# A change to a kernel

A Trainium2 kernel in Tile for eight cores. Each change is traced through the code before it is run; then its result is given, and at the end why.

## The inputs

From the reference program:

~~~python
kernel_name = 'mk_prb_d2_jaxref_r4_8b3d3a'
~~~

The reference program's inputs, by name, type and shape, before any split over the cores:

~~~text
L0_attn_x: bfloat16 [8, 1024, 256]
L0_attn_Wq: bfloat16 [256, 256]
L0_attn_Wk: bfloat16 [256, 256]
L0_attn_Wv: bfloat16 [256, 256]
L0_attn_Wo: bfloat16 [256, 256]
L0_ffn_W_gate: bfloat16 [256, 8]
L0_ffn_b_gate: bfloat16 [8]
L0_ffn_W1: bfloat16 [8, 256, 256]
L0_ffn_b1: bfloat16 [8, 256]
L0_ffn_W2: bfloat16 [8, 256, 256]
L0_ffn_b2: bfloat16 [8, 256]
L1_attn_Wq: bfloat16 [256, 256]
L1_attn_Wk: bfloat16 [256, 256]
L1_attn_Wv: bfloat16 [256, 256]
L1_attn_Wo: bfloat16 [256, 256]
L1_attn_bo: bfloat16 [256]
L1_ffn_We: bfloat16 [8, 256, 256]
L1_ffn_be: bfloat16 [8, 256]
L1_ffn_Wg: bfloat16 [256, 8]
L1_ffn_bg: bfloat16 [8]
~~~

## The kernel

This version passes the check below.

~~~python
from concourse import mybir, bass
AF = mybir.ActivationFunctionType
ALU = mybir.AluOpType
bf = mybir.dt.bfloat16
f32 = mybir.dt.float32
u32 = mybir.dt.uint32
NO_SYNC = mybir.DependencyInfo(mybir.DependencyClass.NoSync, mybir.DependencyReason.DATA)
def input_shard_spec():
    return {"L0_attn_x": (("core_a", "core_b", "hbm"), None, None)}
class K:
    def __init__(self, tc, ins, out):
        self.tc, self.nc, self.ins, self.out = tc, tc.nc, ins, out
    def consts(self):
        nc, cp = self.nc, self.cp
        ident = self.ident = cp.tile([128, 128], bf, name="ident")
        nc.gpsimd.memset(ident[:], 1.0)
        nc.gpsimd.affine_select(ident[:], ident[:], pattern=[[-1, 128]], compare_op=ALU.is_equal, fill=0.0, base=0, channel_multiplier=1)
        par = cp.tile([128, 4], f32, name="par")
        self.even = cp.tile([128, 1], f32, name="even")
        self.odd = cp.tile([128, 1], f32, name="odd")
        nc.gpsimd.memset(par[:], 1.0)
        nc.gpsimd.affine_select(par[:], par[:], pattern=[[-32, 4]], compare_op=ALU.is_ge, fill=0.0, base=0, channel_multiplier=1)
        nc.gpsimd.affine_select(par[:], par[:], pattern=[[32, 4]], compare_op=ALU.is_ge, fill=0.0, base=15, channel_multiplier=-1)
        nc.vector.reduce_sum(self.even[:], par[:], axis=mybir.AxisListType.X)
        nc.vector.tensor_scalar(self.odd[:], self.even[:], -1.0, 1.0, op0=ALU.mult, op1=ALU.add)
        self.mhalf = cp.tile([128, 4], f32, name="mhalf")
        nc.gpsimd.memset(self.mhalf[:], -0.5)
        self.iota = cp.tile([128, 8], f32, name="iota")
        self.V = []
        for l in range(2):
            v = cp.tile([128, 8, 16, 17], bf, name=f"V{l}")
            self.V.append(v)
        nc.gpsimd.memset(self.V[0][:, :, :, 16:17], 1.0)
        self.wpad = []
        for l in range(2):
            w = cp.tile([128, 4, 128], bf, name=f"wpad{l}")
            self.wpad.append(w)
    def load(self):
        nc, cp, ins = self.nc, self.cp, self.ins
        self.x = []
        xv = ins["L0_attn_x"][0].rearrange("(i p) d -> p i d", p=128)
        for g in range(2):
            self.x.append(cp.tile([128, 4, 256], bf, name=f"x{g}"))
        stage = self.ep.tile([128, 32, 256], bf, name="stage", tag="ev1")
        self.raw = {}
        def attn_w(l, i, n, eng):
            t = stage[:, 8 * l + 2 * i:8 * l + 2 * i + 2, :]
            eng.dma_start(out=t, in_=ins[f"L{l}_attn_{n}"][:, :].rearrange("(a p) m -> p a m", p=128))
            self.raw[n, l] = t
        nc.sync.dma_start(out=self.x[0][:, 0:2, :], in_=xv[:, 0:2, :])
        nc.scalar.dma_start(out=self.x[0][:, 2:4, :], in_=xv[:, 2:4, :])
        attn_w(0, 0, "Wq", nc.sync)
        attn_w(0, 1, "Wk", nc.scalar)
        attn_w(0, 2, "Wv", nc.sync)
        nc.scalar.dma_start(out=self.x[1][:], in_=xv[:, 4:8, :])
        self.Wg, self.bg = [], []
        self.brow = []
        for l in range(2):
            self.Wg.append(cp.tile([128, 2, 8], bf, name=f"Wg{l}"))
            self.bg.append(cp.tile([128, 8], bf, name=f"bg{l}"))
            self.brow.append(cp.tile([128, 256], bf, name=f"brow{l}"))
        self.b1 = cp.tile([128, 8, 2], bf, name="b1")
        self.b2 = cp.tile([8, 256], bf, name="b2")
        self.W1 = cp.tile([128, 8, 2, 256], bf, name="W1")
        self.W2 = cp.tile([128, 8, 2, 256], bf, name="W2")
        self.We = cp.tile([128, 8, 2, 256], bf, name="We")
        self.bpad = stage[:, 16:24, :].rearrange("p e (a c) -> p e a c", c=128)
        def gate_w(l, wn, bn):
            nc.sync.dma_start(out=self.Wg[l][:], in_=ins[wn][:, :].rearrange("(a p) e -> p a e", p=128))
            nc.sync.dma_start(out=self.bg[l][:], in_=ins[bn][:].partition_broadcast(128))
        def big(t, n):
            v = ins[n][:, :, :].rearrange("e (a p) h -> p e a h", p=128)
            for q in range(4):
                nc.sync.dma_start(out=t[:, 2 * q:2 * q + 2], in_=v[:, 2 * q:2 * q + 2])
        gate_w(0, "L0_ffn_W_gate", "L0_ffn_b_gate")
        big(self.W1, "L0_ffn_W1")
        nc.sync.dma_start(out=self.b1[:], in_=ins["L0_ffn_b1"][:, :].rearrange("e (a p) -> p e a", p=128))
        nc.sync.dma_start(out=self.b2[:], in_=ins["L0_ffn_b2"][:, :])
        attn_w(0, 3, "Wo", nc.sync)
        big(self.W2, "L0_ffn_W2")
        for i, n in enumerate(("Wq", "Wk", "Wv", "Wo")):
            attn_w(1, i, n, nc.sync)
        gate_w(1, "L1_ffn_Wg", "L1_ffn_bg")
        big(self.We, "L1_ffn_We")
    def late_consts(self):
        nc = self.nc
        for l in range(2):
            nc.gpsimd.memset(self.wpad[l][:], 0.0)
            nc.gpsimd.memset(self.wpad[l][:, :, 8:9], 1.0)
            nc.gpsimd.memset(self.brow[l][:], 0.0)
        nc.sync.dma_start(out=self.brow[1][0:8, :], in_=self.ins["L1_ffn_be"][:, :])
        nc.sync.dma_start(out=self.brow[1][8:9, :], in_=self.ins["L1_attn_bo"][:].unsqueeze(0))
        for e in range(8):
            nc.gpsimd.memset(self.iota[:, e:e + 1], float(e))
        nc.gpsimd.memset(self.V[1][:, :, :, 16:17], 1.0)
        nc.gpsimd.memset(self.bpad, 0.0)
        for e in range(8):
            nc.gpsimd.tensor_copy(self.bpad[:, e, :, e:e + 1], self.b1[:, e, :].unsqueeze(2))
        self.nb1 = self.cp.tile([128, 8, 2], f32, name="nb1")
        nc.vector.tensor_scalar(self.nb1[:], self.b1[:], -1.0, None, op0=ALU.mult)
    def gtile(self, shape, dt, name):
        return self.gp.tile(shape, dt, name=name, tag="g")
    def transpose_weights(self, l, names, evac):
        nc = self.nc
        for n in names:
            raw = self.raw[n, l]
            ps = self.gtile([128, 2, 256], bf, "wT_ps")
            for mb in range(2):
                for nb in range(2):
                    nc.tensor.transpose(ps[:, mb, nb * 128:(nb + 1) * 128], raw[:, nb, mb * 128:(mb + 1) * 128], self.ident[:])
            t = self.cp.tile([128, 2, 256], bf, name=f"{n}T{l}")
            evac(t[:], ps[:])
            self.WT[n, l] = t
            yield 0.4
    def bias_prep(self):
        nc = self.nc
        bp = self.bpad
        ps = self.gtile([128, 256], f32, "b2ps")
        for e in range(8):
            for hb in range(2):
                nc.tensor.matmul(ps[:], bp[:, e, hb, :], self.W2[:, e, hb, :], start=(e + hb == 0), stop=(e == 7 and hb == 1))
        nc.vector.tensor_tensor(self.brow[0][0:8, :], ps[0:8, :], self.b2[:], op=ALU.add)
        yield 0.9
    def ln_proj(self, l, g):
        nc = self.nc
        src = self.x[g] if l == 0 else self.r[0, g]
        st = self.sp.tile([128, 4, 6], f32, name="st")
        mv = self.sp.tile([128, 4, 2], f32, name="mv")
        ve = self.sp.tile([128, 4], f32, name="ve")
        rs = self.sp.tile([128, 4], f32, name="rs")
        xn = self.wp.tile([128, 4, 256], bf, name="xn")
        for i in range(4):
            nc.vector.bn_stats(st[:, i, :], src[:, i, :])
            nc.vector.bn_aggr(mv[:, i, :], st[:, i, :])
        yield 1.0
        nc.vector.tensor_scalar(ve[:], mv[:, :, 1], 1e-5, None, op0=ALU.add)
        nc.gpsimd.tensor_tensor(rs[:], ve[:], self.mhalf[:], op=ALU.pow)
        ps = self.gtile([128, 2, 512], bf, "xT_ps")
        for i in range(4):
            nc.vector.tensor_scalar(xn[:, i, :], src[:, i, :], mv[:, i, 0:1], rs[:, i:i + 1], op0=ALU.subtract, op1=ALU.mult)
            for h in range(2):
                nc.tensor.transpose(ps[:, h, i * 128:(i + 1) * 128], xn[:, i, h * 128:(h + 1) * 128], self.ident[:])
        xT = self.xp.tile([128, 2, 512], bf, name="xT")
        nc.vector.tensor_copy(xT[:], ps[:])
        self.xT[l, g] = xT
        yield 1.0
        for f in range(2):
            fs = slice(f * 128, (f + 1) * 128)
            pq = self.gtile([128, 512], f32, "pq")
            for mb in range(2):
                nc.tensor.matmul(pq[:], self.WT["Wq", l][:, mb, fs], xT[:, mb, :], start=(mb == 0), stop=(mb == 1))
            for par, msk in ((0, self.even), (1, self.odd)):
                q = self.qp.tile([128, 512], bf, name="q")
                nc.vector.tensor_scalar(q[:], pq[:], msk[:], None, op0=ALU.mult)
                self.Q[l, g, f, par] = q
            pk = self.gtile([128, 512], f32, "pk")
            for mb in range(2):
                nc.tensor.matmul(pk[:], self.WT["Wk", l][:, mb, fs], xT[:, mb, :], start=(mb == 0), stop=(mb == 1))
            k = self.kp.tile([128, 512], bf, name="k")
            if l == 0 and g == 0:
                nc.scalar.copy(k[:], pk[:])
            else:
                nc.vector.tensor_copy(k[:], pk[:])
            self.Kt[l, g, f] = k
            yield 1.6
        for i2 in range(2):
            pv = self.gtile([128, 2, 256], f32, "pv")
            for j in range(2):
                i = 2 * i2 + j
                for mb in range(2):
                    nc.tensor.matmul(pv[:, j, :], xT[:, mb, i * 128:(i + 1) * 128], self.WT["Wv", l][:, mb, :], start=(mb == 0), stop=(mb == 1))
            t = 4 * g + 2 * i2
            nc.vector.tensor_copy(self.V[l][:, t:t + 2, :, 0:16], pv[:].rearrange("p j (h d) -> p j h d", d=16))
            yield 0.6
    def batches(self, g):
        diag = [[(p, 0, 0, 0, 512)] for p in (0, 1)]
        diag += [[(p, 1, 128, 0, 384), (p, 3, 384, 384, 128)] for p in (0, 1)]
        diag += [[(0, 2, 256, 0, 256), (1, 2, 256, 256, 256)]]
        full = []
        if g == 1:
            full = [[(p, kb, 0, 0, 512)] for kb in range(4) for p in (0, 1)]
        return [(b, 0, False) for b in full] + [(b, 4 * g, True) for b in diag]
    def attn(self, l, g):
        tc, nc = self.tc, self.nc
        osb = self.op.tile([128, 4, 256], bf, name="osb")
        for f in range(2):
            where = {}
            for b, kb0, diag in self.batches(g):
                S = [self.Sp.tile([128, 2, 512], f32, name="S") for _ in range(2)]
                mms = []
                for (par, kb, q0, c0, w) in b:
                    kbt = kb0 + kb
                    for r in (2, 3, 0, 1):
                        rr = slice(32 * r, 32 * r + 32)
                        m = nc.tensor.matmul(S[r // 2][:, r % 2, c0:c0 + w],
                                             self.Kt[l, kbt // 4, f][rr, (kbt % 4) * 128:(kbt % 4 + 1) * 128],
                                             self.Q[l, g, f, par][rr, q0:q0 + w], start=True, stop=True,
                                             tile_position=(32 * r, 0))
                        if mms:
                            tc.add_manual_dep(m.ins, mms[-1].ins.name, NO_SYNC, reason="keep the row tiles together")
                        mms.append(m)
                P = []
                for s in range(2):
                    p = self.pp.tile([128, 2, 512], bf, name="P")
                    nc.scalar.activation(p[:], S[s][:], AF.Exp, scale=0.25)
                    if diag:
                        cols = sorted(c0 for (_, _, _, c0, _) in b)
                        if len(cols) == 1:
                            ap = p[:, :, 0:128]
                            pat = [[0, 2], [1, 128]]
                        else:
                            ap = p[:].rearrange("p r (c w) -> p r c w", w=128)[:, :, 0:cols[1] // 128 + 1:cols[1] // 128, :]
                            pat = [[0, 2], [0, 2], [1, 128]]
                        nc.gpsimd.affine_select(ap, ap, pattern=pat, compare_op=ALU.is_ge, fill=0.0, base=0, channel_multiplier=-1)
                    P.append(p)
                for (par, kb, q0, c0, w) in b:
                    where[par, kb0 + kb] = (P, c0, q0)
                self.fill(self.credit)
            for h2 in range(2):
                O = self.gtile([128, 2, 8, 17], f32, "O")
                first = True
                for qi in range(2):
                    qt = 2 * h2 + qi
                    nk = 4 * g + qt + 1
                    for kb in reversed(range(nk)):
                        for hh in range(8):
                            r, par = hh // 2, hh % 2
                            P, c0, q0 = where[par, kb]
                            col = c0 + qt * 128 - q0
                            nc.tensor.matmul(O[:, qi, hh, :], P[r // 2][:, r % 2, col:col + 128], self.V[l][:, kb, 8 * f + hh, :],
                                             start=first, stop=(kb == 0), skip_group_check=True)
                            first = False
                la = self.lall[:, l, g, f, h2]
                rl = self.sp.tile([128, 2, 8], f32, name="rl")
                nc.vector.tensor_scalar(la, O[:, :, :, 16], 1e-12, None, op0=ALU.max)
                nc.vector.reciprocal(rl[:], la)
                nc.vector.tensor_tensor(osb[:, 2 * h2:2 * h2 + 2, f * 128:(f + 1) * 128].rearrange("p q (h d) -> p q h d", d=16),
                                        O[:, :, :, 0:16], rl[:].unsqueeze(3).to_broadcast([128, 2, 8, 16]), op=ALU.mult)
        self.osb[l, g] = osb
    def gate(self, l, g):
        nc = self.nc
        xT = self.xT[l, g]
        ps = self.gtile([128, 4, 8], f32, "lg_ps")
        for i in range(4):
            for mb in range(2):
                nc.tensor.matmul(ps[:, i, :], xT[:, mb, i * 128:(i + 1) * 128], self.Wg[l][:, mb, :], start=(mb == 0), stop=(mb == 1))
        lg = self.sp.tile([128, 4, 8], f32, name="lg")
        nc.vector.tensor_tensor(lg[:], ps[:], self.bg[l][:].unsqueeze(1).to_broadcast([128, 4, 8]), op=ALU.add)
        mx = self.sp.tile([128, 4, 8], f32, name="mx")
        ix = self.sp.tile([128, 4, 8], u32, name="ix")
        for i in range(4):
            nc.vector.max(mx[:, i, :], lg[:, i, :])
            nc.vector.max_index(ix[:, i, :], mx[:, i, :], lg[:, i, :])
        yield 0.5
        ixf = self.sp.tile([128, 4, 2], f32, name="ixf")
        nc.vector.tensor_copy(ixf[:], ix[:, :, 0:2])
        if l == 0:
            gv = mx
        else:
            gv = self.sp.tile([128, 4, 2], f32, name="gv")
            d = self.sp.tile([128, 4], f32, name="d")
            ed = self.sp.tile([128, 4], f32, name="ed")
            nc.vector.tensor_tensor(d[:], mx[:, :, 1], mx[:, :, 0], op=ALU.subtract)
            nc.scalar.activation(ed[:], d[:], AF.Exp)
            nc.vector.tensor_scalar(d[:], ed[:], 1.0, None, op0=ALU.add)
            nc.vector.reciprocal(gv[:, :, 0], d[:])
            nc.vector.tensor_tensor(gv[:, :, 1], gv[:, :, 0], ed[:], op=ALU.mult)
        wa = self.sp.tile([128, 4, 8], f32, name="wa")
        wb = self.sp.tile([128, 4, 8], f32, name="wb")
        for i in range(4):
            nc.vector.tensor_scalar(wa[:, i, :], self.iota[:], ixf[:, i, 0:1], gv[:, i, 0:1], op0=ALU.is_equal, op1=ALU.mult)
            nc.vector.tensor_scalar(wb[:, i, :], self.iota[:], ixf[:, i, 1:2], gv[:, i, 1:2], op0=ALU.is_equal, op1=ALU.mult)
        yield 0.7
        wpad = self.wpad[l]
        nc.vector.tensor_tensor(wpad[:, :, 0:8], wa[:], wb[:], op=ALU.add)
        pt = self.gtile([128, 4, 128], bf, "wT2_ps")
        for i in range(4):
            nc.tensor.transpose(pt[:, i, :], wpad[:, i, :], self.ident[:])
        wT = self.wp.tile([128, 512], bf, name="wT")
        nc.vector.tensor_copy(wT[:], pt[:].rearrange("p i t -> p (i t)"))
        dr = self.drp.tile([8, 512], bf, name=f"wd{l}{g}")
        nc.sync.dma_start(out=dr[:, :], in_=wT[0:8, :])
        wbc = self.bp.tile([128, 8, 512], bf, name="wbc")
        nc.sync.dma_start(out=wbc[:], in_=dr[:, :].partition_broadcast(128))
        self.wT[l, g], self.wbc[l, g] = wT, wbc
        yield 0.4
    def moe(self, l, g):
        nc = self.nc
        xT, wT, wbc = self.xT[l, g], self.wT[l, g], self.wbc[l, g]
        hs = self.hp.tile([128, 8, 2, 512], bf, name="hs")
        for e in range(8):
            if l == 0:
                for hb in range(2):
                    ph = self.gtile([128, 512], f32, "ph")
                    for mb in range(2):
                        nc.tensor.matmul(ph[:], self.W1[:, e, mb, hb * 128:(hb + 1) * 128], xT[:, mb, :], start=(mb == 0), stop=(mb == 1))
                    nc.vector.scalar_tensor_tensor(hs[:, e, hb, :], ph[:], self.nb1[:, e, hb:hb + 1], wbc[:, e, :], op0=ALU.max, op1=ALU.mult)
                    yield 0.7
            else:
                nc.vector.tensor_tensor(hs[:, e], xT[:], wbc[:, e, :].unsqueeze(1).to_broadcast([128, 2, 512]), op=ALU.mult)
                yield 0.5
        W = self.W2 if l == 0 else self.We
        src = self.x[g] if l == 0 else self.r[0, g]
        r = self.rp.tile([128, 4, 256], f32, name="r")
        for i in range(4):
            ts = slice(i * 128, (i + 1) * 128)
            py = self.gtile([128, 256], f32, "py")
            nc.tensor.matmul(py[:], wT[:, ts], self.brow[l][:], start=True, stop=False)
            for e in range(8):
                for hb in range(2):
                    nc.tensor.matmul(py[:], hs[:, e, hb, ts], W[:, e, hb, :], start=False, stop=(e == 7 and hb == 1))
                if e == 3:
                    yield 1.0
            nc.vector.tensor_tensor(r[:, i, :], py[:], src[:, i, :], op=ALU.add)
            yield 1.0
        self.r[l, g] = r
    def fin(self, l, g):
        nc = self.nc
        osb, r = self.osb[l, g], self.r[l, g]
        if l == 1:
            ob = self.obp.tile([128, 4, 256], bf, name="ob")
        for i2 in range(2):
            pt = self.gtile([128, 2, 2, 128], bf, "oT_ps")
            for j in range(2):
                for h in range(2):
                    nc.tensor.transpose(pt[:, j, h, :], osb[:, 2 * i2 + j, h * 128:(h + 1) * 128], self.ident[:])
            oT = self.wp.tile([128, 2, 2, 128], bf, name="oT")
            nc.vector.tensor_copy(oT[:], pt[:])
            po = self.gtile([128, 2, 256], f32, "po")
            for j in range(2):
                for h in range(2):
                    nc.tensor.matmul(po[:, j, :], oT[:, j, h, :], self.WT["Wo", l][:, h, :], start=(h == 0), stop=(h == 1))
            dst = r if l == 0 else ob
            nc.vector.tensor_tensor(dst[:, 2 * i2:2 * i2 + 2, :], po[:], r[:, 2 * i2:2 * i2 + 2, :], op=ALU.add)
            yield 0.6
        if l == 1:
            self.ob[g] = ob
    def gather(self):
        tc, nc = self.tc, self.nc
        ev = [self.drp.tile([8, 128, 4, 256], bf, name="ev0"), self.ep.tile([128, 8, 4, 256], bf, name="ev1")]
        pats = ["R p i d -> S R p i d", "R p i d -> S p R i d"]
        with tc.collective(replica_groups=[list(range(8))], shared_outs=[e[:] for e in ev], sems=2) as cc:
            incs = [cc.remote_dma_broadcast_einops(ev[g][:], self.ob[g][:], remote_sem=cc.sems[g], repeat=pats[g]) for g in range(2)]
            for g in range(2):
                cc.wait_inc(cc.sems[g], incs[g], acquire=[ev[g][:]])
        for r in range(8):
            for g in range(2):
                src = ev[0][r] if g == 0 else ev[1][:, r]
                (nc.sync if r % 2 else nc.scalar).dma_start(out=self.out[r, 512 * g:512 * g + 512, :].rearrange("(i p) d -> p i d", p=128), in_=src)
    def add(self, name, gen):
        self.queue.append((name, gen))
    def fill(self, cost):
        self.bank = min(self.bank + cost, 3.0)
        while self.queue and self.bank > 0:
            name, gen = self.queue[0]
            try:
                self.bank -= next(gen)
            except StopIteration:
                self.queue.pop(0)
    def need(self, name):
        while any(n == name for n, _ in self.queue):
            n, gen = self.queue[0]
            for _ in gen:
                pass
            self.queue.pop(0)
    def run(self):
        from contextlib import ExitStack
        tc, nc = self.tc, self.nc
        with ExitStack() as es:
            pool = lambda n, b: es.enter_context(tc.sbuf_pool(name=n, bufs=b))
            self.cp, self.sp, self.wp = pool("const", 1), pool("small", 2), pool("work", 2)
            self.xp, self.qp, self.kp = pool("xT", 3), pool("q", 8), pool("k", 8)
            self.pp, self.op = pool("P", 32), pool("osb", 2)
            self.bp, self.hp, self.rp = pool("wbc", 1), pool("hs", 1), pool("r", 3)
            self.ep, self.obp = pool("ev", 1), pool("ob", 2)
            self.drp = es.enter_context(tc.tile_pool(name="dr", bufs=1, space=bass.MemoryType.DRAM))
            self.Sp = es.enter_context(tc.psum_pool(name="S", bufs=3))
            self.gp = es.enter_context(tc.psum_pool(name="g", bufs=2))
            self.WT, self.xT, self.Q, self.Kt = {}, {}, {}, {}
            self.osb, self.wT, self.wbc, self.r, self.ob = {}, {}, {}, {}, {}
            self.queue, self.bank, self.credit = [], 0.0, 0.9
            self.load()
            self.consts()
            self.lall = self.cp.tile([128, 2, 2, 2, 2, 2, 8], f32, name="lall")
            ve = lambda o, i: nc.vector.tensor_copy(o, i)
            self.add("wT", self.transpose_weights(0, ("Wq", "Wk", "Wv"), lambda o, i: nc.scalar.copy(o, i)))
            self.add("p00", self.ln_proj(0, 0))
            self.need("p00")
            self.late_consts()
            self.add("p01", self.ln_proj(0, 1))
            self.add("g00", self.gate(0, 0))
            self.add("bias", self.bias_prep())
            self.add("m00", self.moe(0, 0))
            self.attn(0, 0)
            self.need("p01")
            self.add("wT", self.transpose_weights(0, ("Wo",), ve))
            self.add("f00", self.fin(0, 0))
            self.add("wT", self.transpose_weights(1, ("Wq", "Wk", "Wv", "Wo"), ve))
            self.add("p10", self.ln_proj(1, 0))
            self.add("g01", self.gate(0, 1))
            self.add("m01", self.moe(0, 1))
            self.attn(0, 1)
            self.need("p10")
            self.add("f01", self.fin(0, 1))
            self.add("p11", self.ln_proj(1, 1))
            self.add("g10", self.gate(1, 0))
            self.attn(1, 0)
            self.need("p11")
            self.add("m10", self.moe(1, 0))
            self.add("f10", self.fin(1, 0))
            self.add("g11", self.gate(1, 1))
            self.add("m11", self.moe(1, 1))
            self.attn(1, 1)
            self.add("f11", self.fin(1, 1))
            self.need("f11")
            self.gather()
def kernel(tc, ins, outs):
    K(tc, ins, outs[0]).run()
~~~

## The check

Each version is built for the chip and then run in the instruction-level simulator with its race detector on. The run must end, and the outputs must be finite and agree with the reference within bounds. A version can fail by a data race, a semaphore race, a deadlock, NaN or inf, wrong values, a read of memory that it has not written, or a refusal by the build. The simulator fills memory that was never written with NaN and refuses most reads of bytes that still belong to an earlier tile. Tile gives a tile its slot at its first write; tiles of one tag take their slots in the order in which the code first writes them, while other ready work may be reordered; a deadlock over slots is found when the kernel is built.

## Change 1, to the kernel above

~~~diff
--- before.py
+++ after.py
@@ -41,7 +41,7 @@
         xv = ins["L0_attn_x"][0].rearrange("(i p) d -> p i d", p=128)
         for g in range(2):
             self.x.append(cp.tile([128, 4, 256], bf, name=f"x{g}"))
-        stage = self.ep.tile([128, 32, 256], bf, name="stage", tag="ev1")
+        stage = self.stp.tile([128, 32, 256], bf, name="stage")
         self.raw = {}
         def attn_w(l, i, n, eng):
             t = stage[:, 8 * l + 2 * i:8 * l + 2 * i + 2, :]
@@ -96,6 +96,7 @@
         nc.gpsimd.memset(self.bpad, 0.0)
         for e in range(8):
             nc.gpsimd.tensor_copy(self.bpad[:, e, :, e:e + 1], self.b1[:, e, :].unsqueeze(2))
+        yield 0.1
         self.nb1 = self.cp.tile([128, 8, 2], f32, name="nb1")
         nc.vector.tensor_scalar(self.nb1[:], self.b1[:], -1.0, None, op0=ALU.mult)
     def gtile(self, shape, dt, name):
@@ -121,122 +122,131 @@
                 nc.tensor.matmul(ps[:], bp[:, e, hb, :], self.W2[:, e, hb, :], start=(e + hb == 0), stop=(e == 7 and hb == 1))
         nc.vector.tensor_tensor(self.brow[0][0:8, :], ps[0:8, :], self.b2[:], op=ALU.add)
         yield 0.9
-    def ln_proj(self, l, g):
-        nc = self.nc
+    def ln_proj(self, l, h):
+        nc = self.nc
+        g, o = h // 2, 2 * (h % 2)
+        first = l == 0 and h == 0
         src = self.x[g] if l == 0 else self.r[0, g]
-        st = self.sp.tile([128, 4, 6], f32, name="st")
-        mv = self.sp.tile([128, 4, 2], f32, name="mv")
-        ve = self.sp.tile([128, 4], f32, name="ve")
-        rs = self.sp.tile([128, 4], f32, name="rs")
-        xn = self.wp.tile([128, 4, 256], bf, name="xn")
-        for i in range(4):
-            nc.vector.bn_stats(st[:, i, :], src[:, i, :])
+        st = self.sp.tile([128, 2, 6], f32, name="st")
+        mv = self.sp.tile([128, 2, 2], f32, name="mv")
+        ve = self.sp.tile([128, 2], f32, name="ve")
+        rs = self.sp.tile([128, 2], f32, name="rs")
+        xn = self.wp.tile([128, 2, 256], bf, name="xn")
+        for i in range(2):
+            nc.vector.bn_stats(st[:, i, :], src[:, o + i, :])
             nc.vector.bn_aggr(mv[:, i, :], st[:, i, :])
+        nc.vector.tensor_scalar(ve[:], mv[:, :, 1], 1e-5, None, op0=ALU.add)
+        nc.gpsimd.tensor_tensor(rs[:], ve[:], self.mhalf[:, 0:2], op=ALU.pow)
+        for i in range(2):
+            nc.vector.tensor_scalar(xn[:, i, :], src[:, o + i, :], mv[:, i, 0:1], rs[:, i:i + 1], op0=ALU.subtract, op1=ALU.mult)
         yield 1.0
-        nc.vector.tensor_scalar(ve[:], mv[:, :, 1], 1e-5, None, op0=ALU.add)
-        nc.gpsimd.tensor_tensor(rs[:], ve[:], self.mhalf[:], op=ALU.pow)
-        ps = self.gtile([128, 2, 512], bf, "xT_ps")
-        for i in range(4):
-            nc.vector.tensor_scalar(xn[:, i, :], src[:, i, :], mv[:, i, 0:1], rs[:, i:i + 1], op0=ALU.subtract, op1=ALU.mult)
-            for h in range(2):
-                nc.tensor.transpose(ps[:, h, i * 128:(i + 1) * 128], xn[:, i, h * 128:(h + 1) * 128], self.ident[:])
-        xT = self.xp.tile([128, 2, 512], bf, name="xT")
-        nc.vector.tensor_copy(xT[:], ps[:])
-        self.xT[l, g] = xT
-        yield 1.0
+        ps = self.gtile([128, 2, 256], bf, "xT_ps")
+        for i in range(2):
+            for c in range(2):
+                nc.tensor.transpose(ps[:, c, i * 128:(i + 1) * 128], xn[:, i, c * 128:(c + 1) * 128], self.ident[:])
+        if h % 2 == 0:
+            self.xT[l, g] = self.xp.tile([128, 2, 512], bf, name="xT")
+        xT = self.xT[l, g][:, :, o * 128:(o + 2) * 128]
+        nc.vector.tensor_copy(xT, ps[:])
+        yield 0.6
         for f in range(2):
             fs = slice(f * 128, (f + 1) * 128)
-            pq = self.gtile([128, 512], f32, "pq")
+            pqk = self.gtile([128, 2, 256], f32, "pqk")
+            for j, n in enumerate(("Wq", "Wk")):
+                for mb in range(2):
+                    nc.tensor.matmul(pqk[:, j, :], self.WT[n, l][:, mb, fs], xT[:, mb, :], start=(mb == 0), stop=(mb == 1))
+            q = self.qp.tile([128, 2, 256], bf, name="q")
+            k = self.kp.tile([128, 256], bf, name="k")
+            for par, msk in ((0, self.even), (1, self.odd)):
+                nc.vector.tensor_scalar(q[:, par, :], pqk[:, 0, :], msk[:], None, op0=ALU.mult)
+            if first:
+                nc.scalar.copy(k[:], pqk[:, 1, :])
+            else:
+                nc.vector.tensor_copy(k[:], pqk[:, 1, :])
+            self.Q[l, h, f], self.Kt[l, h, f] = q, k
+            yield 1.1
+        pv = self.gtile([128, 2, 256], f32, "pv")
+        for j in range(2):
             for mb in range(2):
-                nc.tensor.matmul(pq[:], self.WT["Wq", l][:, mb, fs], xT[:, mb, :], start=(mb == 0), stop=(mb == 1))
-            for par, msk in ((0, self.even), (1, self.odd)):
-                q = self.qp.tile([128, 512], bf, name="q")
-                nc.vector.tensor_scalar(q[:], pq[:], msk[:], None, op0=ALU.mult)
-                self.Q[l, g, f, par] = q
-            pk = self.gtile([128, 512], f32, "pk")
-            for mb in range(2):
-                nc.tensor.matmul(pk[:], self.WT["Wk", l][:, mb, fs], xT[:, mb, :], start=(mb == 0), stop=(mb == 1))
-            k = self.kp.tile([128, 512], bf, name="k")
-            if l == 0 and g == 0:
-                nc.scalar.copy(k[:], pk[:])
-            else:
-                nc.vector.tensor_copy(k[:], pk[:])
-            self.Kt[l, g, f] = k
-            yield 1.6
-        for i2 in range(2):
-            pv = self.gtile([128, 2, 256], f32, "pv")
-            for j in range(2):
-                i = 2 * i2 + j
-                for mb in range(2):
-                    nc.tensor.matmul(pv[:, j, :], xT[:, mb, i * 128:(i + 1) * 128], self.WT["Wv", l][:, mb, :], start=(mb == 0), stop=(mb == 1))
-            t = 4 * g + 2 * i2
-            nc.vector.tensor_copy(self.V[l][:, t:t + 2, :, 0:16], pv[:].rearrange("p j (h d) -> p j h d", d=16))
-            yield 0.6
-    def batches(self, g):
-        diag = [[(p, 0, 0, 0, 512)] for p in (0, 1)]
-        diag += [[(p, 1, 128, 0, 384), (p, 3, 384, 384, 128)] for p in (0, 1)]
-        diag += [[(0, 2, 256, 0, 256), (1, 2, 256, 256, 256)]]
-        full = []
-        if g == 1:
-            full = [[(p, kb, 0, 0, 512)] for kb in range(4) for p in (0, 1)]
-        return [(b, 0, False) for b in full] + [(b, 4 * g, True) for b in diag]
-    def attn(self, l, g):
-        tc, nc = self.tc, self.nc
-        osb = self.op.tile([128, 4, 256], bf, name="osb")
-        for f in range(2):
-            where = {}
-            for b, kb0, diag in self.batches(g):
-                S = [self.Sp.tile([128, 2, 512], f32, name="S") for _ in range(2)]
-                mms = []
-                for (par, kb, q0, c0, w) in b:
-                    kbt = kb0 + kb
-                    for r in (2, 3, 0, 1):
-                        rr = slice(32 * r, 32 * r + 32)
-                        m = nc.tensor.matmul(S[r // 2][:, r % 2, c0:c0 + w],
-                                             self.Kt[l, kbt // 4, f][rr, (kbt % 4) * 128:(kbt % 4 + 1) * 128],
-                                             self.Q[l, g, f, par][rr, q0:q0 + w], start=True, stop=True,
-                                             tile_position=(32 * r, 0))
-                        if mms:
-                            tc.add_manual_dep(m.ins, mms[-1].ins.name, NO_SYNC, reason="keep the row tiles together")
-                        mms.append(m)
-                P = []
-                for s in range(2):
-                    p = self.pp.tile([128, 2, 512], bf, name="P")
-                    nc.scalar.activation(p[:], S[s][:], AF.Exp, scale=0.25)
-                    if diag:
-                        cols = sorted(c0 for (_, _, _, c0, _) in b)
-                        if len(cols) == 1:
-                            ap = p[:, :, 0:128]
-                            pat = [[0, 2], [1, 128]]
-                        else:
-                            ap = p[:].rearrange("p r (c w) -> p r c w", w=128)[:, :, 0:cols[1] // 128 + 1:cols[1] // 128, :]
-                            pat = [[0, 2], [0, 2], [1, 128]]
-                        nc.gpsimd.affine_select(ap, ap, pattern=pat, compare_op=ALU.is_ge, fill=0.0, base=0, channel_multiplier=-1)
-                    P.append(p)
-                for (par, kb, q0, c0, w) in b:
-                    where[par, kb0 + kb] = (P, c0, q0)
-                self.fill(self.credit)
-            for h2 in range(2):
-                O = self.gtile([128, 2, 8, 17], f32, "O")
-                first = True
-                for qi in range(2):
-                    qt = 2 * h2 + qi
-                    nk = 4 * g + qt + 1
-                    for kb in reversed(range(nk)):
-                        for hh in range(8):
-                            r, par = hh // 2, hh % 2
-                            P, c0, q0 = where[par, kb]
-                            col = c0 + qt * 128 - q0
-                            nc.tensor.matmul(O[:, qi, hh, :], P[r // 2][:, r % 2, col:col + 128], self.V[l][:, kb, 8 * f + hh, :],
-                                             start=first, stop=(kb == 0), skip_group_check=True)
-                            first = False
-                la = self.lall[:, l, g, f, h2]
-                rl = self.sp.tile([128, 2, 8], f32, name="rl")
-                nc.vector.tensor_scalar(la, O[:, :, :, 16], 1e-12, None, op0=ALU.max)
-                nc.vector.reciprocal(rl[:], la)
-                nc.vector.tensor_tensor(osb[:, 2 * h2:2 * h2 + 2, f * 128:(f + 1) * 128].rearrange("p q (h d) -> p q h d", d=16),
-                                        O[:, :, :, 0:16], rl[:].unsqueeze(3).to_broadcast([128, 2, 8, 16]), op=ALU.mult)
-        self.osb[l, g] = osb
+                nc.tensor.matmul(pv[:, j, :], xT[:, mb, j * 128:(j + 1) * 128], self.WT["Wv", l][:, mb, :], start=(mb == 0), stop=(mb == 1))
+        nc.vector.tensor_copy(self.V[l][:, 2 * h:2 * h + 2, :, 0:16], pv[:].rearrange("p j (h d) -> p j h d", d=16))
+        yield 0.6
+    def scores(self, slot):
+        nc = self.nc
+        l, h, f, kb = slot
+        q0 = 128 if kb == 2 * h + 1 else 0
+        S = [self.Sp.tile([128, 2, 2, 256 - q0], f32, name="S", tag="S") for _ in range(2)]
+        K, Q = self.Kt[l, kb // 2, f], self.Q[l, h, f]
+        for r in (2, 3, 0, 1):
+            rr = slice(32 * r, 32 * r + 32)
+            nc.tensor.matmul(S[r // 2][:, r % 2], K[rr, (kb % 2) * 128:(kb % 2 + 1) * 128], Q[rr, :, q0:256],
+                             start=True, stop=True, tile_position=(32 * r, 0))
+        return S
+    def exps(self, slot, S):
+        nc = self.nc
+        l, h, f, kb = slot
+        w = 128 if kb == 2 * h + 1 else 256
+        P = []
+        for s in range(2):
+            p = self.pp.tile([128, 2, 2, w], bf, name="P", tag="P")
+            nc.scalar.activation(p[:], S[s][:], AF.Exp, scale=0.25)
+            if kb >= 2 * h:
+                ap = p[:, :, :, 0:128]
+                nc.gpsimd.affine_select(ap, ap, pattern=[[0, 2], [0, 2], [1, 128]], compare_op=ALU.is_ge, fill=0.0, base=0, channel_multiplier=-1)
+            P.append(p)
+        return P
+    def pv(self, l, h, f, Ps):
+        nc = self.nc
+        O = self.gtile([128, 2, 8, 17], f32, "O")
+        first, n = True, 0
+        for kb in range(2 * h + 2):
+            P = Ps[kb]
+            last = kb == 2 * h + 1
+            for qi in ((1,) if last else (0, 1)):
+                for hh in range(8):
+                    r, par = hh // 2, hh % 2
+                    col = 0 if last else 128 * qi
+                    nc.tensor.matmul(O[:, qi, hh, :], P[r // 2][:, r % 2, par, col:col + 128], self.V[l][:, kb, 8 * f + hh, :],
+                                     start=first, stop=(kb == 2 * h + qi), skip_group_check=True)
+                    first = False
+            yield 0.4 if not last else 0.2
+        la = self.lall[:, l, h, f]
+        rl = self.sp.tile([128, 2, 8], f32, name="rl")
+        if f == 0:
+            self.osb[l, h] = self.op.tile([128, 2, 256], bf, name="osb")
+        nc.vector.tensor_scalar(la, O[:, :, :, 16], 1e-12, None, op0=ALU.max)
+        nc.vector.reciprocal(rl[:], la)
+        nc.vector.tensor_tensor(self.osb[l, h][:, :, f * 128:(f + 1) * 128].rearrange("p q (h d) -> p q h d", d=16),
+                                O[:, :, :, 0:16], rl[:].unsqueeze(3).to_broadcast([128, 2, 8, 16]), op=ALU.mult)
+    def attention(self):
+        slots = [(l, h, f, kb) for l in range(2) for h in range(4) for f in range(2) for kb in range(2 * h + 2)]
+        pvq = []
+        Ps = {}
+        def pump(budget):
+            while pvq and budget > 0:
+                key, gen = pvq[0]
+                c = next(gen, None)
+                if c is None:
+                    pvq.pop(0)
+                    if key[2] == 1:
+                        self.done(*key[:2])
+                else:
+                    budget -= c
+            return budget
+        S = self.scores(slots[0])
+        for n, slot in enumerate(slots):
+            l, h, f, kb = slot
+            Ps.setdefault((l, h, f), []).append(self.exps(slot, S))
+            if n + 1 < len(slots):
+                nx = slots[n + 1]
+                if nx[:2] != slot[:2]:
+                    self.need(f"p{nx[0]}{nx[1]}")
+                S = self.scores(nx)
+            left = pump(self.pvrate)
+            self.fill(self.credit)
+            if kb == 2 * h + 1:
+                pvq.append(((l, h, f), self.pv(l, h, f, Ps[l, h, f])))
+        pump(1e9)
     def gate(self, l, g):
         nc = self.nc
         xT = self.xT[l, g]
@@ -295,7 +305,7 @@
                     for mb in range(2):
                         nc.tensor.matmul(ph[:], self.W1[:, e, mb, hb * 128:(hb + 1) * 128], xT[:, mb, :], start=(mb == 0), stop=(mb == 1))
                     nc.vector.scalar_tensor_tensor(hs[:, e, hb, :], ph[:], self.nb1[:, e, hb:hb + 1], wbc[:, e, :], op0=ALU.max, op1=ALU.mult)
-                    yield 0.7
+                    yield 0.65
             else:
                 nc.vector.tensor_tensor(hs[:, e], xT[:], wbc[:, e, :].unsqueeze(1).to_broadcast([128, 2, 512]), op=ALU.mult)
                 yield 0.5
@@ -309,44 +319,44 @@
             for e in range(8):
                 for hb in range(2):
                     nc.tensor.matmul(py[:], hs[:, e, hb, ts], W[:, e, hb, :], start=False, stop=(e == 7 and hb == 1))
-                if e == 3:
-                    yield 1.0
+                if e % 2:
+                    yield 0.55
             nc.vector.tensor_tensor(r[:, i, :], py[:], src[:, i, :], op=ALU.add)
-            yield 1.0
         self.r[l, g] = r
-    def fin(self, l, g):
-        nc = self.nc
-        osb, r = self.osb[l, g], self.r[l, g]
+    def fin(self, l, h):
+        nc = self.nc
+        g, o = h // 2, 2 * (h % 2)
+        osb, r = self.osb[l, h], self.r[l, g]
+        pt = self.gtile([128, 2, 2, 128], bf, "oT_ps")
+        for c in range(2):
+            for j in range(2):
+                nc.tensor.transpose(pt[:, j, c, :], osb[:, j, c * 128:(c + 1) * 128], self.ident[:])
+        oT = self.wp.tile([128, 2, 2, 128], bf, name="oT")
+        nc.vector.tensor_copy(oT[:], pt[:])
+        yield 0.6
+        po = self.gtile([128, 2, 256], f32, "po")
+        for j in range(2):
+            for c in range(2):
+                nc.tensor.matmul(po[:, j, :], oT[:, j, c, :], self.WT["Wo", l][:, c, :], start=(c == 0), stop=(c == 1))
+        if l == 0:
+            dst = r[:, o:o + 2, :]
+        else:
+            self.ob[h] = self.obp.tile([128, 2, 256], bf, name="ob")
+            dst = self.ob[h][:]
+        nc.vector.tensor_tensor(dst, po[:], r[:, o:o + 2, :], op=ALU.add)
+        yield 0.6
         if l == 1:
-            ob = self.obp.tile([128, 4, 256], bf, name="ob")
-        for i2 in range(2):
-            pt = self.gtile([128, 2, 2, 128], bf, "oT_ps")
-            for j in range(2):
-                for h in range(2):
-                    nc.tensor.transpose(pt[:, j, h, :], osb[:, 2 * i2 + j, h * 128:(h + 1) * 128], self.ident[:])
-            oT = self.wp.tile([128, 2, 2, 128], bf, name="oT")
-            nc.vector.tensor_copy(oT[:], pt[:])
-            po = self.gtile([128, 2, 256], f32, "po")
-            for j in range(2):
-                for h in range(2):
-                    nc.tensor.matmul(po[:, j, :], oT[:, j, h, :], self.WT["Wo", l][:, h, :], start=(h == 0), stop=(h == 1))
-            dst = r if l == 0 else ob
-            nc.vector.tensor_tensor(dst[:, 2 * i2:2 * i2 + 2, :], po[:], r[:, 2 * i2:2 * i2 + 2, :], op=ALU.add)
-            yield 0.6
-        if l == 1:
-            self.ob[g] = ob
-    def gather(self):
+            self.share(h)
+            yield 0.1
+    def share(self, h):
         tc, nc = self.tc, self.nc
-        ev = [self.drp.tile([8, 128, 4, 256], bf, name="ev0"), self.ep.tile([128, 8, 4, 256], bf, name="ev1")]
-        pats = ["R p i d -> S R p i d", "R p i d -> S p R i d"]
-        with tc.collective(replica_groups=[list(range(8))], shared_outs=[e[:] for e in ev], sems=2) as cc:
-            incs = [cc.remote_dma_broadcast_einops(ev[g][:], self.ob[g][:], remote_sem=cc.sems[g], repeat=pats[g]) for g in range(2)]
-            for g in range(2):
-                cc.wait_inc(cc.sems[g], incs[g], acquire=[ev[g][:]])
-        for r in range(8):
-            for g in range(2):
-                src = ev[0][r] if g == 0 else ev[1][:, r]
-                (nc.sync if r % 2 else nc.scalar).dma_start(out=self.out[r, 512 * g:512 * g + 512, :].rearrange("(i p) d -> p i d", p=128), in_=src)
+        ev = self.ep.tile([128, 8, 2, 256], bf, name="ev")
+        with tc.collective(replica_groups=[list(range(8))], shared_outs=[ev[:]], sems=1) as cc:
+            inc = cc.remote_dma_broadcast_einops(ev[:], self.ob[h][:], remote_sem=cc.sems[0], repeat="R p i d -> S p R i d")
+            cc.wait_inc(cc.sems[0], inc, acquire=[ev[:]])
+        for i in range(2):
+            t = 256 * h + 128 * i
+            (nc.sync, nc.scalar)[i].dma_start(out=self.out[:, t:t + 128, :].rearrange("r p d -> p r d"), in_=ev[:, :, i, :])
     def add(self, name, gen):
         self.queue.append((name, gen))
     def fill(self, cost):
@@ -369,50 +379,64 @@
         with ExitStack() as es:
             pool = lambda n, b: es.enter_context(tc.sbuf_pool(name=n, bufs=b))
             self.cp, self.sp, self.wp = pool("const", 1), pool("small", 2), pool("work", 2)
-            self.xp, self.qp, self.kp = pool("xT", 3), pool("q", 8), pool("k", 8)
-            self.pp, self.op = pool("P", 32), pool("osb", 2)
+            self.xp, self.qp, self.kp = pool("xT", 3), pool("q", 6), pool("k", 12)
+            self.pp, self.op = pool("P", 26), pool("osb", 3)
             self.bp, self.hp, self.rp = pool("wbc", 1), pool("hs", 1), pool("r", 3)
-            self.ep, self.obp = pool("ev", 1), pool("ob", 2)
+            self.stp = pool("stage", 1)
+            self.ep, self.obp = pool("ev", 2), pool("ob", 2)
             self.drp = es.enter_context(tc.tile_pool(name="dr", bufs=1, space=bass.MemoryType.DRAM))
             self.Sp = es.enter_context(tc.psum_pool(name="S", bufs=3))
             self.gp = es.enter_context(tc.psum_pool(name="g", bufs=2))
             self.WT, self.xT, self.Q, self.Kt = {}, {}, {}, {}
             self.osb, self.wT, self.wbc, self.r, self.ob = {}, {}, {}, {}, {}
-            self.queue, self.bank, self.credit = [], 0.0, 0.9
+            self.queue, self.bank, self.credit, self.pvrate = [], 0.0, 1.3, 0.8
             self.load()
             self.consts()
-            self.lall = self.cp.tile([128, 2, 2, 2, 2, 2, 8], f32, name="lall")
-            ve = lambda o, i: nc.vector.tensor_copy(o, i)
-            self.add("wT", self.transpose_weights(0, ("Wq", "Wk", "Wv"), lambda o, i: nc.scalar.copy(o, i)))
-            self.add("p00", self.ln_proj(0, 0))
-            self.need("p00")
-            self.late_consts()
-            self.add("p01", self.ln_proj(0, 1))
-            self.add("g00", self.gate(0, 0))
-            self.add("bias", self.bias_prep())
-            self.add("m00", self.moe(0, 0))
-            self.attn(0, 0)
-            self.need("p01")
-            self.add("wT", self.transpose_weights(0, ("Wo",), ve))
+            self.lall = self.cp.tile([128, 2, 4, 2, 2, 8], f32, name="lall")
+            with tc.manual_schedule(engines={mybir.EngineType.PE}):
+                self.main()
+    def done(self, l, h):
+        ve = lambda o, i: self.nc.vector.tensor_copy(o, i)
+        if (l, h) == (0, 0):
             self.add("f00", self.fin(0, 0))
-            self.add("wT", self.transpose_weights(1, ("Wq", "Wk", "Wv", "Wo"), ve))
+        elif (l, h) == (0, 1):
+            self.add("f01", self.fin(0, 1))
+            self.add("wT1", self.transpose_weights(1, ("Wq", "Wk", "Wv", "Wo"), ve))
             self.add("p10", self.ln_proj(1, 0))
+            self.add("p11", self.ln_proj(1, 1))
             self.add("g01", self.gate(0, 1))
             self.add("m01", self.moe(0, 1))
-            self.attn(0, 1)
-            self.need("p10")
-            self.add("f01", self.fin(0, 1))
-            self.add("p11", self.ln_proj(1, 1))
+        elif (l, h) == (0, 2):
+            self.add("f02", self.fin(0, 2))
+            self.add("p12", self.ln_proj(1, 2))
+        elif (l, h) == (0, 3):
+            self.add("f03", self.fin(0, 3))
+            self.add("p13", self.ln_proj(1, 3))
             self.add("g10", self.gate(1, 0))
-            self.attn(1, 0)
-            self.need("p11")
             self.add("m10", self.moe(1, 0))
+        elif (l, h) == (1, 0):
             self.add("f10", self.fin(1, 0))
+        elif (l, h) == (1, 1):
+            self.add("f11", self.fin(1, 1))
             self.add("g11", self.gate(1, 1))
             self.add("m11", self.moe(1, 1))
-            self.attn(1, 1)
-            self.add("f11", self.fin(1, 1))
-            self.need("f11")
-            self.gather()
+        else:
+            self.add(f"f1{h}", self.fin(1, h))
+    def main(self):
+        nc = self.nc
+        ve = lambda o, i: nc.vector.tensor_copy(o, i)
+        self.add("wT", self.transpose_weights(0, ("Wq", "Wk", "Wv"), lambda o, i: nc.scalar.copy(o, i)))
+        self.add("p00", self.ln_proj(0, 0))
+        self.need("p00")
+        self.add("p01", self.ln_proj(0, 1))
+        self.add("late", self.late_consts())
+        self.add("wTo", self.transpose_weights(0, ("Wo",), ve))
+        self.add("p02", self.ln_proj(0, 2))
+        self.add("g00", self.gate(0, 0))
+        self.add("p03", self.ln_proj(0, 3))
+        self.add("bias", self.bias_prep())
+        self.add("m00", self.moe(0, 0))
+        self.attention()
+        self.need("f13")
 def kernel(tc, ins, outs):
     K(tc, ins, outs[0]).run()
~~~

### Trace

1. Diff, hunk by hunk.
- `load`: `stage` moves from `ep` tag `ev1` to its own pool `stp`, 16384 bytes.
- `late_consts`: becomes a generator, with a yield before `nb1`.
- `ln_proj`: works on half groups h of 256 tokens; q is `[128,2,256]`, k is `[128,256]`, `xT` is written in two halves.
- `attn` and `batches` become `scores`, `exps`, `pv`, `attention`; S becomes `[128,2,2,256-q0]` f32 under tag S; the manual dependencies go.
- `moe`: yields move to every second e.
- `fin` works per h; `gather` becomes `share` per h, with ev `[128,8,2,256]`, two buffers.
- `run`: q 6, k 12, P 26, osb 3, ev 2; PE is under `manual_schedule`; `done` and `main` queue the work.

2. SBUF space, bytes per partition.
- const 50816, small 1984, work 3 tags x 1024 x 2 = 6144.
- xT 6144, q 6144, k 6144, P 26 x 2048 = 53248, osb 3072.
- wbc 8192, hs 16384, r 12288, stage 16384, ev 16384, ob 2048.
- The sum is 205376. The Trainium skill's SBUF page gives about 208 KiB usable, 212992 bytes. It fits with about 7.4 KiB left.

3. PSUM space. A full S tile is 2*2*256*4 = 4096 bytes, two banks; three buffers take six, and tag g takes two of one bank each. Eight banks in total, so it fits.

4. Can P starve PE, whose order is now fixed? 26 tiles are 13 slots. `pump(0.8)` emits two kb steps per slot at 0.4 each. For h=3 a group has N=8: kb 0 is exponentiated at slot s, its `pv` step comes at s+8; kb 1 at s+8 with lag 7; kb 7 at s+11 with lag 4. The exp of slot m needs slot m-13 released, and that `pv` is already issued by about m-5, ahead of the scores that wait on exp m. At the l=0 to l=1 change the 8-step group takes four pumps, and the short h=0 groups queue briefly behind it. Closed.

5. Can tag g, two slots, deadlock? `pv` holds one O across yields; the head of `queue` holds at most one, for example `py` across `yield 0.55`. Each generator emits its evacuation before its next allocation, and slots come from a free pool. One slot always circulates for the fill work. Closed.

6. Do q and k starve? q is two tiles per h, six slots. `p03` reuses (0,0), whose scores are slots 0 to 3; `p03` begins after about 10.9 cost units at 1.3 a slot, past slot 7. `p11` reuses (0,2), slots 12 to 23; the cost before it is about 43.8, slot 33. `p12` and `p13` reuse (0,3) and (1,0), well past. k tiles 8 to 11 are fresh for `p10` and `p11`; `p12` reuses released slots, one of them (0,0)'s k, last read at slot 39, and is forced at slot 51. Closed.

7. Are names defined before use? `need(f"p{l}{h}")` does nothing if the name was never queued. `p10` and `p11` are added at `done(0,1)`, `p12` at `done(0,2)`, `p13` at `done(0,3)`, all before their transitions. The queue puts `late` before `g00`, `m00` before `f00`, `f01` before `p11`, `m01` before `f02`. `self.nb1` is made in `late` before `m00`. No missing key, no unwritten read.

8. Masks and sums. For kb=2h, columns 0:128 of each parity are masked by q-k>=0; the second 128 are later queries and stay. For kb=2h+1, q0=128 and width 128, the diagonal block. `pv` takes column 0 for that last kb and only qi=1. O is 1088 bytes, one bank; only the first matmul has `start`, so later columns find clear bits and overwrite, then accumulate. Values agree.

9. Score layout, full width. Slot 0 is (0,0,0,0): q0=0, S `[128,2,2,256]`. `S[r // 2][:, r % 2]` spans 512 f32 = 2048 bytes, so r%2=0 is one bank and r%2=1 the next. Row tiles 2,3 and 0,1 write four different banks.

10. Score layout, diagonal end. Slot 1 is (0,0,0,1): `q0 = 128 if kb == 2 * h + 1`, so S is `[128,2,2,128]`, 2048 bytes in all. `S[1][:, 0]` covers bytes 0 to 1023 and `S[1][:, 1]` bytes 1024 to 2047 of the same bank. The tag only sizes the slot at 4096 bytes; it does not stretch the strides. r=2 and r=3 are issued back to back, with `tile_position=(32 * r, 0)`, each to all 128 output partitions. r=0 and r=1 do the same in `S[0]`.

11. Is there an order between r=2 and r=3? Both are TensorE instructions, so Tile gives queue order only, and `manual_schedule` fixes issue order, not exclusion. The Trainium skill's TensorE page says matmuls on distinct row groups run concurrently, starting about 4 ns apart. Its PSUM page says different row tiles cannot access one bank at the same time, that software must prevent it, and that two such writes into one bank and quadrant raise `PSUM_COLLISION`. N is 256 columns here, so the overlap is long. No semaphore or third instruction lies between them. The old code kept each r%2 at a 512-f32 stride, a separate bank, even for narrow pieces. The suspicion stands.

12. The rest. `share` takes a fresh ev buffer, waits with `acquire` before the output DMAs, and each ev byte is stored once. `wbc` and `hs`, one buffer each, are reused in queue order `g00`, `m00`, `g01`, `m01`, `g10`, `m10`, `g11`, `m11`. The stage pool no longer shares bytes with ev. Nothing here breaks.

13. Weighing: the build shows no space, name or slot failure. The bank conflict arises at slot 1 and again at every kb=2h+1 slot, on every schedule, because the four matmuls are adjacent in a fixed PE order. The forecast is a PSUM bank conflict between row tiles, reported as a data race.

Verdict before the run: it fails with a data race (chance of passing: 7 in 100).

### Result

The version failed with a data race.

~~~text
concourse.bass_interp.WorkerRaceCondition: Worker process crashed during simulation: 1 (exit code 1), 2 (exit code 1), 3 (exit code 1), 4 (exit code 1), 5 (exit code 1), 6 (exit code 1), 7 (exit code 1), 8 (exit code 1)
Worker 1 raised bass_rust.PsumBankConflict: PSUM bank conflict (core 0): PE WRITE(S_289) and the earlier PE WRITE(S_289) both use PSUM bank 2, partitions 0-31, and nothing orders them: the earlier instruction is PE instruction #66 and engine PE is only synchronized with PE instructions through #40. PSUM collision: two Tensor Engine matmuls from different row tiles (stationary operands at SBUF partitions 64 and 96, tiling mode 32x128) write the same PSUM bank quadrant (partitions 0-127 and 0-127) without ordering. The PE array runs different row tiles of one tiling mode concurrently; on trn2 th [cut]
Prior Instruction I-290 :  PE Matmult out=[dt.float32@S_289_set:[[512, 128], [1, 256]]] in=[dt.bfloat16@q_255_set+32896:[[512, 32], [256, 2], [1, 128]], dt.bfloat16@k_256_set+16512:[[256, 32], [1, 128]]] start_tensor_calc=True stop_tensor_calc=True tile_size=(32, 128) tile_position=(64, 0) ldweights=False  layer=timed_kernel
Current Instruction I-291 :  PE Matmult out=[dt.float32@S_289_set+256:[[512, 128], [1, 256]]] in=[dt.bfloat16@q_255_set+49280:[[512, 32], [256, 2], [1, 128]], dt.bfloat16@k_256_set+24704:[[256, 32], [1, 128]]] start_tensor_calc=True stop_tensor_calc=True tile_size=(32, 128) tile_position=(96, 0) ldweights=False  layer=timed_kernel
Prior Instruction Traceback:
File "kernel.py", line 442, in kernel
K(tc, ins, outs[0]).run()
File "kernel.py", line 397, in run
self.main()
File "kernel.py", line 439, in main
self.attention()
File "kernel.py", line 244, in attention
S = self.scores(
~~~

## Trying a fix

Steps 10 and 11 found this: I-290 and I-291 are r=2 and r=3, at 64 and 96, writing `S_289` and `S_289+256` floats, both in bank 2. The message is cut. Every kb=2h+1 slot needs a 512-float `r % 2` stride, in allocation, write and read.

~~~diff
--- before.py
+++ after.py
@@ -176,9 +176,9 @@
         l, h, f, kb = slot
         q0 = 128 if kb == 2 * h + 1 else 0
-        S = [self.Sp.tile([128, 2, 2, 256 - q0], f32, name="S", tag="S") for _ in range(2)]
+        S = [self.Sp.tile([128, 2, 2, 256], f32, name="S", tag="S") for _ in range(2)]
         K, Q = self.Kt[l, kb // 2, f], self.Q[l, h, f]
         for r in (2, 3, 0, 1):
             rr = slice(32 * r, 32 * r + 32)
-            nc.tensor.matmul(S[r // 2][:, r % 2], K[rr, (kb % 2) * 128:(kb % 2 + 1) * 128], Q[rr, :, q0:256],
+            nc.tensor.matmul(S[r // 2][:, r % 2, :, 0:256 - q0], K[rr, (kb % 2) * 128:(kb % 2 + 1) * 128], Q[rr, :, q0:256],
                              start=True, stop=True, tile_position=(32 * r, 0))
         return S
@@ -190,5 +190,5 @@
         for s in range(2):
             p = self.pp.tile([128, 2, 2, w], bf, name="P", tag="P")
-            nc.scalar.activation(p[:], S[s][:], AF.Exp, scale=0.25)
+            nc.scalar.activation(p[:], S[s][:, :, :, 0:w], AF.Exp, scale=0.25)
             if kb >= 2 * h:
                 ap = p[:, :, :, 0:128]
~~~

Every S tile is now 4096 bytes, so the four row tiles write four separate banks at both widths. The slot size was already that, so PSUM still holds eight banks. The narrow write and read step 256 floats between parities, and only written columns are read. The remaining risks are a refusal of the strided output and a fault later in the run, in the four collectives, which the early stop hid. Chance of passing: 80 in 100.

The patched version passed the check.

The run bears out the forecast: it passes with the strided output accepted, and no collective fault appeared. The patch cures the fault by giving the row tiles separate banks. It adds no wait and gives up none of the change, since the slot already held 4096 bytes. It was not run on a chip, and its three changed lines were tested only together. No other printed place needs it.

## Why change 1 failed

The deciding rule is in the message and in the Trainium skill's PSUM page: different row tiles may not access one PSUM bank at the same time, and software must keep them apart. Before the change the 512-float stride protected the same row order. A chip would be harmed: that page measured error 1004 for such writes from 4 fp32 columns up, and these have 256.

The trace in hindsight. The forecast before the first run was right, and steps 10 and 11 decided it.

Step 6 is false where it says "(0,0)'s k, last read at slot 39": slot 39 is (0,3,1,7) and reads `Kt[0, 3, 1]`. The k of (0,0) is last read at slot 33, with kb = 1, so the reuse at slot 51 stays safe. Step 12 is false in "takes a fresh ev buffer": `pool("ev", 2)` serves four `share` calls, so the third and fourth reuse a buffer.

The patched version's pass settles, in the build and the simulator, the space, slot, naming and mask doubts of steps 2 to 8. It changes only the shape of the S tile, whose slot is still 4096 bytes, and the matmul output and exp input that use it.

To carry over. When a change narrows a PSUM tile that row tiles of one tiling mode write back to back, recompute the byte stride between their slices, whatever size the tag's slot has. Row tiles of one tiling mode that write the same 32-partition quadrants must land in different 2 KiB banks, or the later write must be made to wait until the earlier one has finished; queue order is not such a wait.
